# A change to a kernel

A Trainium2 kernel in raw Bass. Each change is traced through the code before it is run; then its result is given, and at the end why.

## The inputs

From the reference program:

~~~python
kernel_name = 'mk_gnn_preln_d1_gnn_r16_673c24'
~~~

The reference program's inputs, by name, type and shape:

~~~text
x: float32 [1024, 512]
src: int32 [16384]
dst: int32 [16384]
L0_gnn_cond: float32 [16, 256, 512]
L0_gnn_bn_w: float32 [512]
L0_gnn_bn_b: float32 [512]
L0_gnn_gcn_in_w: float32 [512, 512]
L0_gnn_gcn_in_b: float32 [512]
L0_gnn_gcn_out_w: float32 [512, 512]
L0_gnn_gcn_out_b: float32 [512]
L0_gnn_Wq: float32 [4, 512, 512]
L0_gnn_Wk: float32 [4, 512, 512]
L0_gnn_Wv: float32 [4, 512, 512]
L0_gnn_Wo: float32 [4, 512, 512]
L0_gnn_ln2_w: float32 [4, 512]
L0_gnn_ln2_b: float32 [4, 512]
L0_gnn_ln3_w: float32 [4, 512]
L0_gnn_ln3_b: float32 [4, 512]
L0_gnn_geglu_w: float32 [4, 512, 4096]
L0_gnn_geglu_b: float32 [4, 4096]
L0_gnn_ffo_w: float32 [4, 2048, 512]
L0_gnn_ffo_b: float32 [4, 512]
~~~

## The kernel

This version passes the check below. Parts that the changes do not touch are left out, as marked.

~~~python
import concourse.bass as bass
from concourse import mybir
from contextlib import ExitStack
def gnn_preln_kernel(
    nc: bass.Bass,
    x: bass.AP,
    src: bass.AP,
    dst: bass.AP,
    condT: bass.AP,
    pieces: bass.AP,
    cols: bass.AP,
    rows: bass.AP,
    out: bass.AP,
):
# ... lines 15 to 24 left out
    NT, KC = N // P, D // P
    GROUPS = condT.shape[0]
# ... lines 27 to 31 left out
    DRAM_FIRST, DRAM_LAYER = 10, 32
    L = (pieces.shape[0] - DRAM_FIRST) // DRAM_LAYER
    UNITS = GROUPS * PAIRS
    MG = 8
    PIECES = 28
    FIRST_PIECES = 6
    BLOCKS = 7
    STEPS = 7
    SETS = 2 * (MG - 1)
# ... lines 41 to 45 left out
    LAST_PIECE = FIRST_PIECES + PIECES * L - 2
# ... lines 47 to 68 left out
    assert NT == GROUPS and L * 32 == 128 and FLUSH * FLUSHES == CHUNKS + NT - 1 and CHUNKS == P
# ... lines 70 to 73 left out
    with ExitStack() as ctx:
# ... lines 75 to 128 left out
        (h,), (oh_s, oh_d, iota0, iota1, shift, minus, before, ones16, ind, ge, per_col, need_row) = overlay(
            [("h", [P, NT, D], f32)],
            [("oh_s", [P, RING, P], f16), ("oh_d", [P, RING, HALF], f16), ("iota0", [P, SLOTS + 1], f16),
             ("iota1", [P, HALF], f16), ("shift", [P, HALF], f16), ("minus", [P, P], f16),
             ("before", [P, P], f16), ("ones16", [P, P], f16), ("ind", [P, NT, P], f16),
             ("ge", [P, SLOTS], f16), ("per_col", [P, NT], f16), ("need_row", [P, P], f16)])
        (w_hi,), (_, dig_h, xs_a), (wk_hi, wv_hi, t1_s, t2_s), (_, raw0) = overlay(
            [("w_hi", [P, 4, KC, D], f32r)],
            [("over_wq_hi", [P, KC, D], f32), ("dig_h", [P, NT, HALF], f32), ("xs_a", [P, NT // 2, D], f32)],
            [("wk_hi", [P, 2, BLOCKS, 256], f32r), ("wv_hi", [P, 2, BLOCKS, 256], f32r),
             ("t1_s", [P, 2, M], f32), ("t2_s", [P, 2, M], f32)],
            [("over_wk_hi", [P, 2, BLOCKS, 256], f32), ("raw0", [P, 2, 1024], f32)])
        (w_lo,), (_, dig_l, xs_b), (wk_lo, wv_lo, kv_12, kv_21), (_, wq_first) = overlay(
            [("w_lo", [P, 4, KC, D], f32r)],
            [("over_wq_lo", [P, KC, D], f32), ("dig_l", [P, NT, HALF], f32), ("xs_b", [P, NT // 2, D], f32)],
            [("wk_lo", [P, 2, BLOCKS, 256], f32r), ("wv_lo", [P, 2, BLOCKS, 256], f32r),
             ("kv_12", [P, 2, 256], f32), ("kv_21", [P, 2, 256], f32)],
            [("over_wk_lo", [P, 2, BLOCKS, 256], f32), ("wq_first", [P, KC, D], f32)])
        (at_hi,), (far,), (cb, qbd01_b), xT3 = overlay(
            [("at_hi", [P, NT, N], f32r)],
            [("far", [P, 2, RING, P], f32)],
            [("cb", [P, BLOCKS, 2, 2, M], f32r), ("qbd01_b", [P, 2, 2, 2, P], f32r)],
# ... lines 151 to 171 left out
        (d_low, d_high), (xs_hi,), (xT2_hi, xT2_lo), (wo_hi, wo_lo), (_, wo_raw), (f0_hi, f0_lo) = overlay(
            [("d_low", [P, CHUNKS, 32], f16), ("d_high", [P, 32, CHUNKS], f16)],
            [("xs_hi", [P, NT, D], f32r)],
            [("xT2_hi", [P, KC, HALF], f32r), ("xT2_lo", [P, KC, HALF], f32r)],
# ... lines 176 to 178 left out
        (xs_lo,), (z3,), (f1_hi, f1_lo) = overlay(
            [("xs_lo", [P, NT, D], f32r)],
            [("z3", [P, NT, D], f32)],
# ... lines 182 to 250 left out
        cb_s = nc.dram_tensor("cb_s", [GROUPS, BLOCKS, P, 4 * M], f32, kind="Internal").ap()
# ... lines 252 to 279 left out
        c_hi, c_lo, c_sum = sem("c_hi"), sem("c_lo"), sem("c_sum")
# ... lines 281 to 293 left out
        z2_ok, t2_mm, full2_ok, x2_hi_ok, x2_ok = (sem("z2_ok"), sem("t2_mm"), sem("full2_ok"),
                                                   sem("x2_hi_ok"), sem("x2_ok"))
        q_mm, q_ok, qb_hi_ok, qb_ok, qb_zero = (sem("q_mm"), sem("q_ok"),
# ... lines 297 to 312 left out
        def bits(ap):
            return ap.bitcast(f32)
# ... lines 315 to 324 left out
        KEYS, VALUES = 0, 1
# ... lines 326 to 345 left out
        def cond_block_bits(j):
            return bits(cb[:, j].rearrange("p a k m -> p (a k m)"))
# ... lines 348 to 369 left out
        def loads(l, r):
            before_it = (1, 1)[r % 2] + l * len([n for n in PLAIN_PIECES if n % 2 == r % 2])
            here = PLAIN_PIECES + (KEY_PIECE if l == L - 1 else [])
# ... lines 373 to 377 left out
        def down_bank(q, t):
            c = t // 4 if q < MG - 1 else 1 - t // 4
            return set_banks(min(q + 1, MG - 1), c)[t % 4]
# ... lines 381 to 384 left out
        def x_block(n, tiles):
            row, col = {11: (0, 0), 12: (0, 1), 21: (1, 0), 22: (1, 1)}[n]
            return z3[:, 4 * col + tiles.start:4 * col + tiles.stop, 256 * row:256 * row + 256]
# ... lines 388 to 396 left out
        FIRST = 4
        z2_first = [flat(o_full[:, :, :]), full[:, 0, :], full[:, 1, :], flat(pe_[:, :, :])]
        first_stats, first_mv = x_stats[:, 0:FIRST, :], x_mv[:, 0:FIRST, :]
        first_veps, first_rstd = x_veps[:, 0:FIRST], x_veps[:, FIRST:2 * FIRST]
        FIRST_BANK = (4, 5, 6, 7)
        T2_ORDER = (0, 1, 2, 3), (0, 1, 3, 2)
        def t2_place(use, k):
            return FIRST * use + T2_ORDER[use].index(k)
        def t2_bank(use, k):
            return S_BANK if use and k == 3 else FIRST_BANK[k]
        def q_of(t):
            return z3[:, t, :]
        @block.sync
        def _(sp):
# ... lines 411 to 439 left out
            sp.dma_start(pick_s, bits(pick0[:, :, :].rearrange("p t n -> p (t n)"))).then_inc(low_out, 16)
            sp.dma_start(low_s, bits(lo_c0[0:PICKS, :])).then_inc(low_out, 16)
# ... lines 442 to 444 left out
            for j in range(BLOCKS):
                sp.wait_ge(c_lo, j + 1)
# ... lines 447 to 449 left out
            def counts_back(n):
                s = TAIL_ORDER[2 * n]
                sp.dma_start(bits(at_hi[:, s:s + 2, :].rearrange("p t n -> p (t n)")), at_s[:, s * N:(s + 2) * N])\
                    .then_inc(at_in[n], 16)
            def layer(l, first=False, last=False):
# ... lines 455 to 463 left out
                sp.wait_ge(q_mm, 2 * FIRST * l + 2 * FIRST)
                load_whole(wo_raw, (pieces[8], pieces[9]) if first else (pieces[base - 3], pieces[base - 1]))
                if first:
                    for g in range(1, GROUPS):
                        for j in range(BLOCKS):
                            sp.wait_ge(c_lo, BLOCKS * g + j + 1)
                            sp.dma_start(cb_s[g, j], cond_block_bits(j)).then_inc(cb_out, 16)
                        if g + 1 < GROUPS:
                            load_raw(g + 1)
                else:
                    for g in range(1, GROUPS):
                        load_blocks(g, range(BLOCKS), STEPS * kv_set(l, g - 1, VALUES))
# ... lines 476 to 489 left out
                for q in range(MG):
                    load_piece(DOWN_PIECE[q], 30 if q == MG - 1 else 2 + 4 * q)
                    if q + 1 < MG:
# ... lines 493 to 501 left out
                sp.wait_ge(h_bias, GROUPS * l + GROUPS)
                sp.dma_start(bias_row[:, :], rows[bass.ds(2 + l, 1), :].partition_broadcast(P)).then_inc(row_in, 16)
                sp.wait_ge(w_ok, FIRST_PIECES + PIECES * l + DOWN_PIECE[MG - 1] + 1)
                if not last:
# ... lines 506 to 510 left out
                    load_blocks(0, range(BLOCKS), None)
                else:
                    sp.wait_ge(block_mm, 7 * (SETS - 1) * L)
                    sp.dma_start(bits(pick1[:, :, :].rearrange("p t n -> p (t n)")), pick_s).then_inc(low_in, 16)
                    sp.dma_start(bits(lo_c1[0:PICKS, :]), low_s).then_inc(low_in, 16)
                    for n in range(NT // 2):
                        counts_back(n)
            for l in range(L):
                layer(l, first=(l == 0), last=(l == L - 1))
# ... lines 520 to 528 left out
            sp.wait_ge(raw_in, 16 * GROUPS)
            sp.wait_ge(cb_out, 16 * BLOCKS * GROUPS)
# ... lines 531 to 533 left out
        def _(pool):
# ... lines 535 to 560 left out
            def w_low(n, slot, hi, lo):
                pool.wait_ge(w_hi_ok, n + 1)
                pool.tensor_tensor(lo, stage[:, slot, :], bits(hi), ALU.subtract).then_inc(w_ok, 1)
# ... lines 564 to 589 left out
            def zero_q():
                for place in (qbd01_a, qbd23, qbd01_b):
                    pool.memset(bits(place[:, :, :, :, :].rearrange("p a b c n -> p (a b c n)")), 0.0)\
                        .then_inc(qb_zero, 1)
            def first_rsqrt(use):
                pool.wait_ge(first_ln, (2 * FIRST + 1) * (use + 1))
                pool.tensor_tensor(first_rstd, first_veps, mhalf[:, 0:FIRST], ALU.pow).then_inc(first_rs, 1)
            def attn_low(kind, k, l):
                n = attn_piece(kind, k, l)
                hi, lo = attn_place(0, kind, k), attn_place(1, kind, k)
                pool.wait_ge(w_hi_ok, n + 1)
                pool.tensor_tensor(lo[:, 0:3, :], stage[:, n % 2, 256:1024].rearrange("p (b n) -> p b n", n=256),
                                   bits(hi[:, 0:3, :]), ALU.subtract)
                pool.tensor_tensor(lo[:, 3:7, :], sums_s[:, :, :], bits(hi[:, 3:7, :]), ALU.subtract)\
                    .then_inc(w_ok, 1)
            def cond_sum(g, n):
# ... lines 606 to 613 left out
                else:
                    pool.wait_ge(c_sum, 4 * g + 2)
                    pool.wait_ge(c_lo, BLOCKS * g + 1)
                pool.tensor_tensor(out, a, b, ALU.subtract).then_inc(c_sum, 1)
            def cond_low(g, j):
                pool.wait_ge(c_hi, BLOCKS * g + j + 1)
                pool.tensor_tensor(cb[:, j, 1], cond_source(g, j), bits(cb[:, j, 0]), ALU.subtract).then_inc(c_lo, 1)
            def wq_low(l, half):
# ... lines 622 to 624 left out
                pool.tensor_tensor(flat(wq_lo[:, k, :]), flat(raw[:, k, :]), flat(bits(wq_hi[:, k, :])),
                                   ALU.subtract).then_inc(whole_ok, 1)
            def wo_low(l, half):
                k = slice(2 * half, 2 * half + 2)
                pool.wait_ge(whole_hi_ok, 4 * l + half + 3)
                pool.tensor_tensor(flat(wo_lo[:, k, :]), flat(wo_raw[:, k, :]), flat(bits(wo_hi[:, k, :])),
                                   ALU.subtract).then_inc(whole_ok, 1)
            def kv_low(l, t, kind, n):
                pool.wait_ge(kv_hi, 3 * kv_set(l, t, kind) + n + 1)
                pool.tensor_tensor(kv_place(1, kind, *KV_LATER[n]), kv_temp(n), bits(kv_place(0, kind, *KV_LATER[n])),
                                   ALU.subtract).then_inc(kv_ok, 1)
# ... lines 636 to 648 left out
            first_sums()
            pool.wait_ge(a_low, NT + 1)
            attn_low(KEYS, 0, 0)
            for n in range(3):
                cond_sum(0, n)
            attn_low(KEYS, 1, 0)
            for half in range(2):
                wq_low(0, half)
            cond_low(0, 0)
            cond_sum(0, 3)
# ... lines 659 to 672 stand in the diff
                    for ks in (slice(0, 2), slice(2, KC)):
                        last = pool.tensor_tensor(xT3_lo[t // 4][:, ks, r],
                                                  z3[:, t, :].rearrange("p (k n) -> p k n", n=P)[:, ks, :],
                                                  bits(xT3_hi[t // 4][:, ks, r]), ALU.subtract)
                    last.then_inc(x3_ok, 1)
                def f_low(q, s, half, c):
                    pool.wait_ge(f_hi_ok, 32 * l + 4 * q + s + 1)
                    pool.tensor_tensor(f_lo[q % 2][:, c, half * HALF:(half + 1) * HALF], ff[:, s % 2, :],
                                       bits(f_hi[q % 2][:, c, half * HALF:(half + 1) * HALF]),
                                       ALU.subtract).then_inc(f_ok, 1)
# ... lines 683 to 685 left out
                def ahead_low(q):
                    if l < L - 1:
                        attn_low(KEYS, q, l + 1)
# ... lines 689 to 693 left out
                def set_low(q, c):
                    r = set_piece(q, c)
                    hi, lo = set_place(0, c), set_place(1, c)
                    full_set = (q, c) == (1, 0)
                    if not full_set:
                        pool.wait_ge(s_ok, 4 * (short_set(l, q, c) + 1))
                    pool.wait_ge(a_hi_ok, SETS * l + 2 * (q - 1) + c + 1)
                    pool.tensor_tensor(lo[:, 0:3, :], stage[:, r % 2, 256:1024].rearrange("p (b n) -> p b n", n=256),
                                       bits(hi[:, 0:3, :]), ALU.subtract)
                    pool.wait_ge(w_hi_ok, FIRST_PIECES + PIECES * l + r + 1)
                    if full_set:
                        pool.tensor_tensor(lo[:, A21, :], stage[:, r % 2, 0:256], bits(hi[:, A21, :]),
                                           ALU.subtract).then_inc(w_ok, 1)
# ... lines 707 to 727 stand in the diff
                        cond_sum(1, n)
                def value_units(t):
                    g, last = t + 1, t == GROUPS - 1
                    if l == 0 and not last:
                        cond_low(g, 0)
                        cond_sum(g, 3)
                        cond_low(g, 1)
                    if last:
                        up_low(0)
                        up_low(1)
                    kv_low(l, t, VALUES, 0)
                    kv_low(l, t, VALUES, 1)
                    if l == 0 and not last:
                        cond_low(g, 2)
                        cond_low(g, 3)
                    if last:
                        x3_low(0)
                        x3_low(1)
                def key_units(t):
                    g, last = t + 1, t == GROUPS - 1
                    kv_low(l, t, VALUES, 2)
                    if l == 0 and not last:
                        cond_low(g, 4)
                    if t and not last:
                        rsqrt(GROUPS * l + t - 1)
                    if l == 0 and not last:
                        cond_low(g, 5)
                        cond_low(g, 6)
                    if t == 0:
                        wo_low(l, 0)
                    if not last:
                        kv_low(l, t + 1, KEYS, 0)
                        kv_low(l, t + 1, KEYS, 1)
                    if t == 0:
                        wo_low(l, 1)
                    if not last:
                        kv_low(l, t + 1, KEYS, 2)
                    if l == 0 and t < GROUPS - 2:
                        for n in range(3):
                            cond_sum(g + 1, n)
                for t in range(GROUPS):
                    value_units(t)
                    key_units(t)
                for t in (NT - 2, NT - 1):
                    rsqrt(GROUPS * l + t)
# ... lines 773 to 780 left out
                for q in range(1, MG):
# ... lines 782 to 787 left out
                    if q + 1 < MG:
# ... lines 789 to 791 left out
                    if q + 1 < MG:
# ... lines 793 to 796 left out
                if l < L - 1:
                    attn_low(VALUES, 0, l + 1)
# ... lines 799 to 802 left out
        def _(act):
# ... lines 804 to 806 left out
            def cond_high(g, j):
                if j == 0:
                    wait_apart(act, raw_in, 16 * g + 16)
                    if g:
                        wait_apart(act, cb_out, 16 * BLOCKS * g)
# ... lines 812 to 814 left out
            def attn_high(kind, k, l):
                n = attn_piece(kind, k, l)
                hi = attn_place(0, kind, k)
                wait_apart(act, attn_in[n % 2], attn_count(kind, k, l))
                act.activation(hi[:, 0:3, :], stage[:, n % 2, 256:1024].rearrange("p (b n) -> p b n", n=256), ACT.Copy)
                act.wait_ge(wa_sum, 4 * attn_number(kind, k, l) + 4)
                act.activation(hi[:, 3:7, :], sums_s[:, :, :], ACT.Copy).then_inc(w_hi_ok, 1)
# ... lines 822 to 917 left out
            def a_digits(f):
# ... lines 919 to 933 left out
                if f == 2:
                    for t in range(2, NT):
                        high(t)
                    for half in range(2):
                        r = slice(half * NT // 2, (half + 1) * NT // 2)
                        act.wait_ge(a_hi, r.stop)
                        act.dma_start(at_s[:, r.start * N:r.stop * N], bits(at_hi[:, r, :].rearrange("p t n -> p (t n)")))\
# ... lines 941 to 976 left out
            attn_high(KEYS, 1, 0)
# ... lines 978 to 984 left out
            for j in range(4, BLOCKS):
                cond_high(0, j)
            for l in range(L):
# ... lines 988 to 1006 left out
                def cond_block(t, j):
                    act.wait_ge(step_mm, STEPS * kv_set(0, t, VALUES) + j + 1)
                    cond_high(t + 1, j)
                def first_x2_high(use, k):
                    act.wait_ge(full2_ok, 2 * FIRST * l + t2_place(use, k) + 1)
                    act.activation(xT2_hi[:, k, :], z3[:, FIRST * use + k, :], ACT.Copy).then_inc(x2_hi_ok, 1)
                def q_copy(use, p):
                    act.wait_ge(q_mm, 2 * FIRST * l + FIRST * use + p + 1)
                    act.activation(z3[:, FIRST * use:FIRST * use + FIRST, p * P:(p + 1) * P],
                                   ps[:, FIRST_BANK[p], :].rearrange("d (t n) -> d t n", n=P), ACT.Copy, scale=Q_SCALE)\
                        .then_inc(q_ok, 1)
                def q_high(t, i):
                    act.wait_ge(q_ok, 2 * FIRST * l + FIRST * (t // FIRST) + FIRST)
# ... lines 1020 to 1033 left out
                def x3_full(t):
                    wait_apart(act, t3_mm, NT * l + t + 1)
                    for k in range(KC):
                        last = act.activation(z3[:, t, k * P:(k + 1) * P],
# ... lines 1038 to 1041 left out
                def x3_high(t):
                    act.wait_ge(full3_ok, NT * l + t + 1)
                    act.activation(xT3_hi[t // 4][:, :, t % 4 * P:(t % 4 + 1) * P],
                                   z3[:, t, :].rearrange("p (k n) -> p k n", n=P), ACT.Copy)\
# ... lines 1046 to 1067 left out
                def value_units(t):
                    u, last = UNITS * l + PAIRS * t, t == GROUPS - 1
                    ahead = l == 0 and not last
                    exp_of(u)
                    kv_first(t, VALUES)
# ... lines 1073 to 1081 left out
                    kv_11_high(t, VALUES)
                    pT_high(u)
                    exp_of(u + 1)
                    kv_high(t, VALUES, 0)
# ... lines 1086 to 1088 left out
                    kv_high(t, VALUES, 1)
# ... lines 1090 to 1094 left out
                    kv_high(t, VALUES, 2)
                    if t:
                        o_high(GROUPS * l + t - 1)
# ... lines 1098 to 1101 left out
                def key_units(t):
                    u, last = UNITS * l + PAIRS * t + 2, t == GROUPS - 1
# ... lines 1104 to 1131 left out
                        x3_high(4)
                    pT_high(u + 1)
                    if not last:
                        kv_high(t + 1, KEYS, 2)
                    else:
                        x3_high(5)
                act.activation(exp_table[:, :], mhalf[:, 0:1], ACT.Exp)
                kv_first(0, KEYS)
                for k in range(KC):
                    first_x2_high(0, k)
# ... lines 1142 to 1154 stand in the diff
                for i in range(2):
                    q_high(0, i)
                if l == 0:
                    attn_high(VALUES, 1, 0)
                for p in range(PAIRS):
                    q_copy(1, p)
                for t in range(GROUPS):
                    value_units(t)
                    key_units(t)
                o_high(GROUPS * l + GROUPS - 1)
# ... lines 1165 to 1173 left out
                def ahead_high(q):
                    act.wait_ge(u_mm, 6 * l + 4)
                    if l < L - 1:
                        attn_high(KEYS, q, l + 1)
                    else:
                        piece_high(KEY_PIECE[q], gcn_place(0, q))
                def blocks_high(q, c):
                    r = set_piece(q, c)
                    wait_apart(act, set_in[c], 64 * ((MG - 1) * l + q))
# ... lines 1183 to 1195 left out
                def t_high(n, part):
                    if (n, part) == (1, 0):
                        act.wait_ge(wo_mm, GROUPS * l + GROUPS)
# ... lines 1199 to 1248 left out
                for q in range(1, MG):
# ... lines 1250 to 1260 left out
                    if q + 1 < MG:
                        blocks_high(q + 1, 0)
                    set_gelu(q, 1, 0)
                    if q + 1 < MG:
                        sums_high(q + 1, 0)
                    f_high(q, 2, 1, 1)
                    set_gelu(q, 1, 1)
                    f_high(q, 3, 0, 1)
                    if q + 1 < MG:
                        blocks_high(q + 1, 1)
                        sums_high(q + 1, 1)
                    if q in KEYS_IN:
                        ahead_high(KEYS_IN.index(q))
                wait_apart(act, block_mm, 7 * (short_set(l, MG - 1, 1) + 1))
# ... lines 1275 to 1281 stand in the diff
            act.wait_ge(qb_zero, 2 * L + 2)
            for t in range(NT):
                act.wait_ge(x_in[t // (NT // 2)], 32)
                act.activation(z_end(t), x_end(t), ACT.Identity, scale=x_rstd[:, t:t + 1], bias=x_nm[:, t:t + 1])\
                    .then_inc(x_end_ok, 1)
            for n in range(NT):
                act.wait_ge(agg_mm, NT + n + 1)
                act.activation(yT_of(0, n), ps[:, n, :], ACT.Copy).then_inc(y_hi, 1)
        @block.vector
        def _(dve):
# ... lines 1292 to 1384 left out
            def attn_sums(kind, k, l):
                n, at = attn_piece(kind, k, l), 4 * attn_number(kind, k, l)
                a21, a11, a12, a22 = (stage[:, n % 2, 256 * m:256 * m + 256] for m in range(4))
                s1, s2, s3, s4 = (sums_s[:, m, :] for m in range(4))
                wait_apart(dve, attn_in[n % 2], attn_count(kind, k, l))
                dve.wait_ge(w_ok, n)
                dve.tensor_tensor(s1, a21, a22, ALU.add).then_inc(wa_sum, 1)
                dve.tensor_tensor(s3, a11, a21, ALU.subtract).then_inc(wa_sum, 1)
                dve.wait_ge(wa_sum, at + 1)
                dve.tensor_tensor(s2, s1, a11, ALU.subtract).then_inc(wa_sum, 1)
                dve.wait_ge(wa_sum, at + 3)
                dve.tensor_tensor(s4, a12, s2, ALU.subtract).then_inc(wa_sum, 1)
            def xs_low(t):
                dve.wait_ge(xs_hi_ok, t + 1)
                dve.scalar_tensor_tensor(xs_lo[:, t, :], ps[:, 4 + t % 4, :], dinv[:, t:t + 1], bits(xs_hi[:, t, :]),
                                         ALU.mult, ALU.subtract).then_inc(xs_lo_ok, 1)
            def gcn_low(n):
                dve.wait_ge(w_hi_ok, n + 1)
                dve.tensor_tensor(gcn_place(1, n), stage[:, n, :], bits(gcn_place(0, n)), ALU.subtract).then_inc(w_ok, 1)
# ... lines 1404 to 1410 left out
            def y_low(k):
# ... lines 1412 to 1416 left out
                dve.tensor_tensor(yT_lo[:, k, :], y_place(k), bits(yT_hi[:, k, :]), ALU.subtract).then_inc(y_lo, 1)
# ... lines 1418 to 1498 left out
            def at_low(t):
                dve.wait_ge(a_hi, t + 1)
                dve.scalar_tensor_tensor(at_lo[:, t, :], at16[:, t, :], FLUSHES * MID_LOW,
                                         bits(at_hi[:, t, :]), ALU.add, ALU.subtract).then_inc(a_lo, 1)
# ... lines 1503 to 1523 left out
            def take_picked(use, n):
                dve.wait_ge(pick_mm, 3 * use + n + 1)
                out = lo_c[use][0:PICKS, (n - 1) * HALF:n * HALF] if n else xs_c[use][0:PICKS, :]
                dve.tensor_copy(out, ps[0:PICKS, NT - 1, :]).then_inc(picked, 1)
# ... lines 1528 to 1538 left out
            for t in range(3, NT):
                add_last(t)
            for t in range(2):
                at_low(t)
            dve.wait_ge(a_hi, NT)
            dve.tensor_scalar(heavy[:, :], rows_sum[:, :], HEAVY, None, ALU.is_ge).then_inc(heavy_ok, 1)
            at_low(2)
            dve.wait_ge(order_mm, 1)
            dve.wait_ge(heavy_ok, 1)
            dve.scalar_tensor_tensor(seat[:, :], ps[:, NT - 1, 0:NT], 1.0, heavy[:, :], ALU.add, ALU.mult)\
                .then_inc(seat_ok, 1)
# ... lines 1550 to 1558 stand in the diff
                    dve.wait_ge(x1_ok, NT + t + 1)
                    dve.scalar_tensor_tensor(h[:, t, :], ps[:, t, :], dinv[:, t:t + 1], z_end(t),
                                             ALU.mult, ALU.add).then_inc(res_ok, 1)
                else:
                    dve.wait_ge(agg_mm, t + 1)
                    dve.scalar_tensor_tensor(h[:, t, :], ps[:, t, :], dinv[:, t:t + 1], bias_row[:, :],
                                             ALU.mult, ALU.add).then_inc(gcn_ok, 1)
            def hs_low(t):
                dve.wait_ge(xs_hi_ok, NT + TAIL_ORDER.index(t) + 1)
                dve.scalar_tensor_tensor(hs_lo[:, t, :], h[:, t, :], dinv[:, t:t + 1], bits(xs_hi[:, t, :]),
                                         ALU.mult, ALU.subtract).then_inc(xs_lo_ok, 1)
            def y_end_low(n):
                dve.wait_ge(y_hi, KC + n + 1)
                dve.tensor_tensor(yT_of(1, n), ps[:, n, :], bits(yT_of(0, n)), ALU.subtract).then_inc(y_lo, 1)
            def gcn_end():
# ... lines 1574 to 1578 left out
                take_picked(1, 0)
                dve.wait_ge(row_in, 16 * (L + 3))
# ... lines 1581 to 1591 left out
            def first_stats_of(use, t):
                dve.bn_stats(first_stats[:, t, :], h[:, FIRST * (use % 2) + t, :]).then_inc(first_ln, 1)
            def first_aggregates(use):
                dve.wait_ge(first_ln, (2 * FIRST + 1) * use + FIRST)
                for t in range(FIRST):
                    dve.bn_aggr(first_mv[:, t, :], first_stats[:, t, :]).then_inc(first_ln, 1)
                dve.wait_ge(first_ln, (2 * FIRST + 1) * use + 2 * FIRST)
                dve.tensor_scalar(first_veps, first_mv[:, :, 1], EPS, None, ALU.add).then_inc(first_ln, 1)
            def first_z2(use, tiles):
                if tiles[0] == 0:
                    dve.wait_ge(first_rs, use + 1)
                if use % 2:
                    dve.wait_ge(t2_mm, FIRST * use)
                for t in tiles:
                    dve.tensor_scalar(z2_first[t], h[:, FIRST * (use % 2) + t, :], first_mv[:, t, 0:1], first_rstd[:, t:t + 1],
# ... lines 1607 to 1612 left out
            for t in range(1, FIRST):
# ... lines 1614 to 1619 left out
            first_z2(0, range(FIRST))
            dve.wait_ge(gcn_ok, NT)
            for l in range(L):
# ... lines 1623 to 1634 left out
                def kv_11_low(t, kind):
                    dve.wait_ge(kv_11_hi, kv_set(l, t, kind) + 1)
                    dve.tensor_tensor(kv_place(1, kind, 0, 0), kv_bank(A_BANK), bits(kv_place(0, kind, 0, 0)),
                                      ALU.subtract).then_inc(kv_11, 1)
                def kv_late(t, kind, which):
                    n = kv_set(l, t, kind)
                    bank, other = ((C_BANK, kv_2), (B_BANK, kv_5), (B_BANK, kv_2))[which]
                    dve.wait_ge(step_mm, STEPS * n + 5 + which)
                    dve.wait_ge(kv_sum, 5 * n + 2)
                    dve.tensor_tensor(wide(kv_temp(which)), ps[:, bank, :], wide(other[:, :, :]), ALU.add)\
                        .then_inc(kv_sum, 1)
                def first_x2_full(use, k):
                    wait_apart(dve, t2_mm, 2 * FIRST * l + t2_place(use, k) + 1)
                    dve.tensor_scalar(z3[:, FIRST * use + k, :], ps[:, t2_bank(use, k), :],
                                      cols_sb[:, bass.ds(COL["ln2_w"] + KC * l + k, 1)],
                                      cols_sb[:, bass.ds(COL["ln2_b"] + KC * l + k, 1)],
                                      ALU.mult, ALU.add).then_inc(full2_ok, 1)
                def first_x2_low(use, k):
                    wait_apart(dve, full2_ok, 2 * FIRST * l + t2_place(use, k) + 1)
                    dve.wait_ge(x2_hi_ok, 2 * FIRST * l + t2_place(use, k) + 1)
                    dve.tensor_tensor(xT2_lo[:, k, :], z3[:, FIRST * use + k, :], bits(xT2_hi[:, k, :]), ALU.subtract)\
                        .then_inc(x2_ok, 1)
                def q_low(t, i):
                    dve.wait_ge(qb_hi_ok, kv_set(l, t, i) + 1)
                    for e in range(2):
                        r = slice(64 * e, 64 * e + 64)
                        last = dve.tensor_tensor(
                            qbd(1, t, 2 * i)[r, :, :, r],
                            q_of(t)[r, 2 * i * P:2 * i * P + 2 * P].rearrange("d (p b n) -> d p b n", p=2, b=2),
                            bits(qbd(0, t, 2 * i)[r, :, :, r]), ALU.subtract)
                    last.then_inc(qb_ok, 1)
# ... lines 1666 to 1675 left out
                def o_low(g):
                    dve.wait_ge(o_hi_ok, g + 1)
                    dve.tensor_tensor(oT_lo[:, :, :], o_full[:, :, :], bits(oT_hi[:, :, :]), ALU.subtract)\
                        .then_inc(o_ok, 1)
# ... lines 1680 to 1686 left out
                def pT_low(u):
                    dve.wait_ge(pT_hi_ok, u + 1)
                    dve.tensor_tensor(pT[:, u % 2, :, 1, :], ps[:, T_BANK, :].rearrange("p (c n) -> p c n", n=P),
                                      bits(pT[:, u % 2, :, 0, :]), ALU.subtract)\
                        .then_inc(pT_ok, 1)
                def residual(g, k):
                    dve.wait_ge(wo_mm, GROUPS * l + g + 1)
                    dve.tensor_tensor(h[:, g, :], h[:, g, :], ps[:, Y_BANK, :], ALU.add).then_inc(h_att, 1)
                    wait_apart(dve, h_att, GROUPS * l + g + 2)
                    norm_stats(k, [h[:, g, :]])
                def z3_of(g, k):
                    norm_wait(k)
                    dve.tensor_scalar(z3[:, g, :], h[:, g, :], mv[:, 0:1], rstd[:, 0:1],
                                      ALU.subtract, ALU.mult).then_inc(z3_ok, 1)
                def add_bias(g):
                    dve.wait_ge(z3_ok, GROUPS * l + g + 1)
                    dve.tensor_tensor(h[:, g, :], h[:, g, :], bias_row[:, :], ALU.add).then_inc(h_bias, 1)
                def x3_low(t):
                    r = slice(t % 4 * P, (t % 4 + 1) * P)
                    wait_apart(dve, x3_hi_ok, NT * l + t + 1)
                    wait_apart(dve, x3_ok, 2 + NT * l + t)
                    dve.tensor_tensor(xT3_lo[t // 4][:, :, r], z3[:, t, :].rearrange("p (k n) -> p k n", n=P),
                                      bits(xT3_hi[t // 4][:, :, r]), ALU.subtract).then_inc(x3_ok, 1)
                def value_units(t):
                    u = UNITS * l + PAIRS * t
                    softmax(u)
                    kv_two(t, VALUES)
# ... lines 1714 to 1756 stand in the diff
                        x3_low(3)
# ... lines 1758 to 1768 stand in the diff
                kv_two(0, KEYS)
# ... lines 1770 to 1796 stand in the diff
                    value_units(t)
                    key_units(t)
                def value_bias(q, c):
                    return cols_sb[:, bass.ds(COL["geglu_b"] + 32 * l + 2 * q + c, 1)]
                def mlp_step(s):
                    n = 32 * l + s
                    dve.wait_ge(f_ok, n + 1)
                    dve.wait_ge(gel_ok, n + 1)
                    dve.scalar_tensor_tensor(ff[:, s % 2, :], ps[:, step_bank(0, 0, s, 0), :], value_bias(0, s % 2),
                                             gel[:, s % 2, :], ALU.add, ALU.mult).then_inc(ff_ok, 1)
# ... lines 1807 to 1814 left out
                def t_low(n, part):
                    wait_apart(dve, t_hi_ok, 7 * l + 3 * part + {1: 1, 3: 2, 2: 3}[n])
                    dve.tensor_tensor(t_split(1, n, T_TILES[part]), t_whole(n, T_TILES[part]),
                                      bits(t_split(0, n, T_TILES[part])), ALU.subtract).then_inc(t_lo_ok, 1)
                def t4_low():
                    wait_apart(dve, t_hi_ok, 7 * l + 7)
                    dve.tensor_tensor(t_split(1, 4, slice(0, 4)), t_whole(4, slice(0, 4)),
                                      bits(t_split(0, 4, slice(0, 4))), ALU.subtract).then_inc(t_lo_ok, 1)
                def weight_sums(q, c):
# ... lines 1824 to 1829 left out
                    wait_apart(dve, set_in[c], 64 * ((MG - 1) * l + q))
# ... lines 1831 to 1872 left out
                def add_down(q, tiles):
                    for t in tiles:
# ... lines 1875 to 1877 left out
                        if l == L - 1 or q < MG - 1:
                            continue
                        if 1 <= t <= FIRST:
                            wait_apart(dve, h_ffo, 64 * l + 64 - NT + t)
                            first_stats_of(2 * l + 2, t - 1)
                        if t == FIRST:
                            first_aggregates(2 * l + 2)
                        if t >= NT - 2:
                            first_z2(2 * l + 2, range(2) if t == NT - 2 else range(2, FIRST))
                add_bias(NT - 2)
                x3_low(NT - 2)
                t_sums(0, (1,))
                residual(NT - 1, GROUPS * l + NT - 1)
                z3_of(NT - 1, GROUPS * l + NT - 1)
# ... lines 1892 to 1894 left out
                x3_low(NT - 1)
# ... lines 1896 to 1910 left out
                for q in range(1, MG):
                    if q > 1:
                        set_first(q, 0)
                        set_last(q, 0)
                    set_first(q, 1)
                    if q + 1 < MG:
                        weight_sums(q + 1, 0)
                    set_last(q, 1)
                    add_down(q - 1, range(3))
                    if q + 1 < MG:
                        weight_sums(q + 1, 1)
# ... lines 1922 to 1929 stand in the diff
                wait_apart(dve, h_ffo, 64 * l + 64)
            gcn_end()
        @block.tensor
        def _(pe):
            def product(bank, steps, first=True, last=True):
                n = len(steps)
                for i, (l_hi, l_lo, r_hi, r_lo) in enumerate(steps):
                    pe.matmul(bank, l_hi, r_hi, start=(first and i == 0), stop=False)
                    pe.matmul(bank, l_hi, r_lo, start=False, stop=False)
                    end = pe.matmul(bank, l_lo, r_hi, start=False, stop=(last and i == n - 1))
# ... lines 1940 to 2124 left out
            for l in range(L):
                def kv_step(t, kind, j):
                    n = kv_set(l, t, kind)
                    if kind == KEYS and l == 0:
                        pe.wait_ge(c_lo, BLOCKS * t + j + 1)
                    elif kind == KEYS and j in (0, 4):
                        pe.wait_ge(cb_in[j // 4], (64, 48)[j // 4] * (GROUPS * (l - 1) + t + 1))
                    if j == 0 and n:
                        pe.wait_ge(kv_11, n)
                    elif j == 1 and n:
                        pe.wait_ge(kv_sum, 5 * n)
                    elif j == 3:
                        pe.wait_ge(kv_p1, n + 1)
                    elif j == 4:
                        pe.wait_ge(kv_sum, 5 * n + 2)
                    elif j == 6:
                        pe.wait_ge(kv_sum, 5 * n + 4)
                    bank = (A_BANK, B_BANK, C_BANK, A_BANK, C_BANK, B_BANK, B_BANK)[j]
                    fresh, w = j in (0, 1, 2, 5), STEP_WEIGHTS[j]
                    for i in range(2):
                        to = ps[:, bank, 256 * i:256 * i + 256]
                        for k in range(2):
                            if kind == KEYS:
                                r = slice(i * P, (i + 1) * P)
                                l_hi, l_lo = wk_hi[:, k, w, r], wk_lo[:, k, w, r]
                                r_hi, r_lo = cb[:, j, 0, k, :], cb[:, j, 1, k, :]
                            else:
                                r = slice(i * P, (i + 1) * P)
                                l_hi, l_lo = cb[:, j, 0, k, r], cb[:, j, 1, k, r]
                                r_hi, r_lo = wv_hi[:, k, w, :], wv_lo[:, k, w, :]
                            pe.matmul(to, l_hi, r_hi, start=(fresh and i == 0 and k == 0), stop=False,
                                      skip_group_check=True)
                            pe.matmul(to, l_hi, r_lo, start=False, stop=False, skip_group_check=True)
                            last = pe.matmul(to, l_lo, r_hi, start=False, stop=(k == 1), skip_group_check=True)
                    last.then_inc(step_mm, 1)
# ... lines 2160 to 2182 left out
                def pv_product(u, t, p):
                    n = kv_set(l, t, VALUES)
# ... lines 2185 to 2205 left out
                def first_t2(use, ks=range(KC)):
                    pe.wait_ge(z2_ok, 2 * FIRST * l + FIRST * use + FIRST)
                    for k in ks:
                        if use and k < 3:
                            pe.wait_ge(q_ok, 2 * FIRST * l + k + 1)
# ... lines 2211 to 2214 left out
                        for t in range(FIRST):
# ... lines 2216 to 2218 left out
                def q_product(use, p):
                    if p == 0:
                        pe.wait_ge(x2_ok, 2 * FIRST * l + FIRST * use + FIRST)
                    if p == 0 and use == 0:
                        pe.wait_ge(whole_ok, 4 * l + 2)
                    if p == 3 and use:
                        pe.wait_ge(q_ok, 2 * FIRST * l + FIRST)
                    r = slice(p * P, (p + 1) * P)
                    product(ps[:, FIRST_BANK[p], :], [(wq_hi[:, k, r], wq_lo[:, k, r], xT2_hi[:, k, :], xT2_lo[:, k, :])
                                                      for k in range(KC)]).then_inc(q_mm, 1)
                def wo_product(g):
                    pe.wait_ge(o_ok, g + 1)
                    if g == GROUPS * l:
# ... lines 2232 to 2234 left out
                def t3(t):
# ... lines 2236 to 2238 left out
                    for k in range(KC):
                        last = pe.transpose(ps[:, T3_BANK[t], k * P:(k + 1) * P], z3[:, t, k * P:(k + 1) * P],
# ... lines 2241 to 2310 left out
                def value_units(t):
                    u, last = UNITS * l + PAIRS * t, t == GROUPS - 1
                    kv_step(t, VALUES, 0)
                    kv_step(t, VALUES, 1)
                    if t:
                        pv_product(u - 2, t - 1, 2)
                    kv_step(t, VALUES, 2)
                    kv_step(t, VALUES, 3)
# ... lines 2319 to 2322 left out
                    kv_step(t, VALUES, 4)
                    kv_step(t, VALUES, 5)
                    if t:
                        pv_product(u - 1, t - 1, 3)
                    kv_step(t, VALUES, 6)
                    p_transpose(u + 1)
                    s_product(u + 2, t, 2)
                def key_units(t):
                    u, last = UNITS * l + PAIRS * t + 2, t == GROUPS - 1
                    if not last:
                        kv_step(t + 1, KEYS, 0)
                        kv_step(t + 1, KEYS, 1)
                    pv_product(u - 2, t, 0)
                    if t:
                        wo_product(GROUPS * l + t - 1)
                    if not last:
                        kv_step(t + 1, KEYS, 2)
                        kv_step(t + 1, KEYS, 3)
# ... lines 2341 to 2347 left out
                    if not last:
                        kv_step(t + 1, KEYS, 4)
                        kv_step(t + 1, KEYS, 5)
                    pv_product(u - 1, t, 1)
                    if not last:
                        kv_step(t + 1, KEYS, 6)
# ... lines 2354 to 2360 left out
                        s_product(u + 2, t + 1, 0)
                    else:
                        pv_product(u + 1, t, 3)
                pe.wait_ge(w_ok, attn_piece(KEYS, 1, l) + 1)
                for j in range(2):
                    kv_step(0, KEYS, j)
                first_t2(0)
                for j in range(2, 5):
                    kv_step(0, KEYS, j)
                for p in range(3):
# ... lines 2371 to 2379 stand in the diff
                pe.wait_ge(w_ok, attn_piece(VALUES, 1, l) + 1)
                for t in range(GROUPS):
                    value_units(t)
                    key_units(t)
                def down_product(q):
                    pe.wait_ge(w_ok, FIRST_PIECES + PIECES * l + DOWN_PIECE[q] + 1)
                    pe.wait_ge(f_ok, 2 + 32 * l + 4 * q + 4)
                    if q < MG - 1:
                        pe.wait_ge(ff_ok, 32 * l + 4 * q + 6)
                    for t in range(NT):
                        if q == MG - 1 and t < 4:
                            pe.wait_ge(h_ffo, 64 * l + 8 * q - 3 + t)
                        elif q < MG - 1 and t == 4:
# ... lines 2393 to 2401 left out
                wo_product(GROUPS * l + GROUPS - 1)
# ... lines 2403 to 2417 left out
                for q in range(2, MG):
# ... lines 2419 to 2421 left out
                down_product(MG - 1)
# ... lines 2423 to 2435 left out
            for banks in (range(KC), range(KC, spare)):
                for s in early:
                    pe.wait_ge(at_in[early.index(s) // 2], 16)
                    scaled(s, 0)
                    for n in banks:
                        pe.wait_ge(h_ffo, 64 * L - NT + n + 1)
# ... lines 2442 to 2446 left out
            pe.wait_ge(h_ffo, 64 * L)
# ... lines 2448 to 2473 left out
def _arrays(inputs):
# ... lines 2475 to 2477 left out
    P, L = 128, a["Wq"].shape[0]
    def square(w):
        return list(w.reshape(2, 2, P, D).transpose(0, 2, 1, 3).reshape(2, P, 1024))
    attention = [[square(a[n][l]) for n in ("Wq", "Wk", "Wv", "Wo")] for l in range(L)]
    attention.append([square(a["gcn_out_w"])] * 4)
    pieces = square(a["gcn_in_w"]) + [p for m in attention[0] for p in m]
    for l in range(L):
# ... lines 2485 to 2510 left out
~~~

## The check

Each version is built for the chip and then run in the instruction-level simulator with its race detector on. The run must end, and the outputs must be finite and agree with the reference within bounds. A version can fail by a data race, a semaphore race, a deadlock, NaN or inf, wrong values, a read of memory that it has not written, or a refusal by the build. The simulator fills memory that was never written with NaN and refuses most reads of bytes that still belong to an earlier tile. The race detector takes semaphore waits and drains, with what follows from them, as order. Queue order serves between TensorE's matmuls and transposes, except in the row-tile case below; on another engine it does not order a compute instruction's write after an earlier compute instruction's read, whatever the distance. It also counts as data races, when nothing orders them, two engines on one PSUM bank and 32-partition quadrant, reads included; two matmuls from different row tiles of one tiling mode into one bank and quadrant; and two Pool instructions in which different Q7 cores both read or both write the same 16 partitions, the cores being counted from each operand's start partition. A wait on an engine's compute instruction covers its earlier compute instructions. Most reads of SBUF or PSUM bytes last written under another tensor's name are refused, padding included.

## Change 1, to the kernel above

~~~diff
--- before.py
+++ after.py
@@ -659,14 +659,12 @@
             cond_low(0, 1)
             first_rsqrt(0)
             pool.wait_ge(z2_ok, FIRST)
-            for j in range(2, BLOCKS):
+            for j in range(2, 5):
+                cond_low(0, j)
+            pool.wait_ge(x2_ok, FIRST)
+            for j in range(5, BLOCKS):
                 cond_low(0, j)
             for l in range(L):
-                def first_x2_low(use, k):
-                    pool.wait_ge(full2_ok, 2 * FIRST * l + t2_place(use, k) + 1)
-                    pool.wait_ge(x2_hi_ok, 2 * FIRST * l + t2_place(use, k) + 1)
-                    pool.tensor_tensor(xT2_lo[:, k, :], z3[:, FIRST * use + k, :], bits(xT2_hi[:, k, :]), ALU.subtract)\
-                        .then_inc(x2_ok, 1)
                 def x3_low(t):
                     r = slice(t % 4 * P, (t % 4 + 1) * P)
                     pool.wait_ge(x3_hi_ok, NT * l + t + 1)
@@ -707,21 +705,18 @@
                     else:
                         pool.tensor_tensor(lo[:, 3:7, :], sums_s[:, :, :], bits(hi[:, 3:7, :]),
                                            ALU.subtract).then_inc(w_ok, 1)
-                for k in range(2):
-                    first_x2_low(0, k)
-                kv_low(l, 0, KEYS, 0)
                 first_rsqrt(2 * l + 1)
                 pool.wait_ge(z2_ok, 2 * FIRST * l + 2 * FIRST)
                 if l == 0:
                     pool.wait_ge(agg_mm, NT)
                     pool.wait_ge(low_out, 32)
+                kv_low(l, 0, KEYS, 0)
                 zero_q()
-                for k in range(2):
-                    first_x2_low(1, k)
+                pool.wait_ge(x2_ok, 2 * FIRST * l + 2 * FIRST)
+                if l == 0:
+                    attn_low(VALUES, 0, 0)
                 for n in range(1, 3):
                     kv_low(l, 0, KEYS, n)
-                if l == 0:
-                    attn_low(VALUES, 0, 0)
                 attn_low(VALUES, 1, l)
                 if l == 0:
                     for n in range(3):
@@ -1142,13 +1137,15 @@
                 kv_11_high(0, KEYS)
                 q_copy(0, 0)
                 kv_high(0, KEYS, 0)
-                for p in range(1, 3):
-                    q_copy(0, p)
+                q_copy(0, 1)
                 if l == 0:
-                    attn_high(VALUES, 0, 0)
-                q_copy(0, 3)
+                    act.wait_ge(c_lo, BLOCKS)
+                attn_high(VALUES, int(l > 0), l)
+                q_copy(0, 2)
+                act.wait_ge(q_mm, 2 * FIRST * l + FIRST)
                 for k in T2_ORDER[1]:
                     first_x2_high(1, k)
+                q_copy(0, 3)
                 for n in range(1, 3):
                     kv_high(0, KEYS, n)
                 act.wait_ge(qb_zero, 3 * l + 3)
@@ -1275,7 +1272,6 @@
                 if l < L - 1:
                     attn_high(VALUES, 0, l + 1)
                     wq_high(l + 1)
-                    attn_high(VALUES, 1, l + 1)
             for t in TAIL_ORDER:
                 act.wait_ge(h_ffo, 64 * L - NT + t + 1)
                 act.activation(xs_hi[:, t, :], h[:, t, :], ACT.Identity, scale=dinv[:, t:t + 1]).then_inc(xs_hi_ok, 1)
@@ -1550,9 +1546,10 @@
             pick_rows()
             for t in range(3, NT):
                 at_low(t)
+            for n in range(2):
+                take_picked(0, n)
             attn_sums(KEYS, 1, 0)
-            for n in range(3):
-                take_picked(0, n)
+            take_picked(0, 2)
             def gcn_out(use, t):
                 if use:
                     dve.wait_ge(g_mm, NT + t + 1)
@@ -1714,43 +1711,46 @@
                     if t > 1:
                         add_bias(t - 2)
                     if t:
+                        q_low(t, 1)
                         o_part(u - 2, 2)
                     kv_five(t, VALUES)
                     kv_11_low(t, VALUES)
+                    pT_low(u)
                     maxima(u + 1)
                     kv_late(t, VALUES, 0)
                     softmax(u + 1)
                     kv_late(t, VALUES, 1)
-                    pT_low(u)
                     if t:
                         o_part(u - 1, 3)
-                        q_low(t, 1)
                     kv_late(t, VALUES, 2)
+                    pT_low(u + 1)
                     maxima(u + 2)
-                    pT_low(u + 1)
                 def key_units(t):
                     u, last = UNITS * l + PAIRS * t + 2, t == GROUPS - 1
+                    if last:
+                        o_low(GROUPS * l + t - 1)
                     softmax(u)
-                    if t:
+                    if t and not last:
                         o_low(GROUPS * l + t - 1)
                     if not last:
                         kv_two(t + 1, KEYS)
                     o_part(u - 2, 0)
                     if not last:
+                        q_low(t + 1, 0)
                         kv_five(t + 1, KEYS)
                     if t:
                         residual(t - 1, GROUPS * l + t - 1)
                     if not last:
                         kv_11_low(t + 1, KEYS)
+                    pT_low(u)
+                    if t:
+                        z3_of(t - 1, GROUPS * l + t - 1)
                     maxima(u + 1)
                     if not last:
                         kv_late(t + 1, KEYS, 0)
                     softmax(u + 1)
                     if not last:
                         kv_late(t + 1, KEYS, 1)
-                    pT_low(u)
-                    if t:
-                        z3_of(t - 1, GROUPS * l + t - 1)
                     o_part(u - 1, 1)
                     if last:
                         x3_low(2)
@@ -1758,11 +1758,11 @@
                         o_part(u, 2)
                         x3_low(4)
                     else:
-                        q_low(t + 1, 0)
                         kv_late(t + 1, KEYS, 2)
+                    pT_low(u + 1)
+                    if not last:
                         maxima(u + 2)
-                    pT_low(u + 1)
-                    if last:
+                    else:
                         o_part(u + 1, 3)
                         x3_low(5)
                         o_low(GROUPS * l + t)
@@ -1770,27 +1770,28 @@
                 for k in range(KC):
                     first_x2_full(0, k)
                 kv_five(0, KEYS)
-                for k in range(2, KC):
+                for k in range(KC):
                     first_x2_low(0, k)
                 kv_11_low(0, KEYS)
                 kv_late(0, KEYS, 0)
                 for t in range(FIRST):
                     first_stats_of(2 * l + 1, t)
                 first_aggregates(2 * l + 1)
+                attn_sums(VALUES, int(l > 0), l)
                 first_z2(2 * l + 1, range(FIRST))
-                if l == 0:
-                    attn_sums(VALUES, 0, 0)
                 for k in T2_ORDER[1][:3]:
                     first_x2_full(1, k)
-                kv_late(0, KEYS, 1)
+                for k in T2_ORDER[1][:2]:
+                    first_x2_low(1, k)
                 first_x2_full(1, 2)
                 for k in T2_ORDER[1][2:]:
                     first_x2_low(1, k)
-                kv_late(0, KEYS, 2)
-                for i in range(2):
-                    q_low(0, i)
+                for n in range(1, 3):
+                    kv_late(0, KEYS, n)
+                q_low(0, 0)
                 if l == 0:
                     attn_sums(VALUES, 1, 0)
+                q_low(0, 1)
                 maxima(UNITS * l)
                 dve.wait_ge(row_in, 16 * l + 48)
                 for t in range(GROUPS):
@@ -1922,8 +1923,6 @@
                     elif l < L - 1:
                         attn_sums(VALUES, 0, l + 1)
                     add_down(q - 1, range(3, NT))
-                    if q == MG - 1 and l < L - 1:
-                        attn_sums(VALUES, 1, l + 1)
                     if q in KEYS_IN and l < L - 1:
                         attn_sums(KEYS, KEYS_IN.index(q), l + 1)
                 add_down(MG - 1, range(NT))
@@ -2371,9 +2370,9 @@
                     q_product(0, p)
                 first_t2(1, T2_ORDER[1][:3])
                 q_product(0, 3)
-                kv_step(0, KEYS, 5)
                 first_t2(1, T2_ORDER[1][3:])
-                kv_step(0, KEYS, 6)
+                for j in range(5, BLOCKS):
+                    kv_step(0, KEYS, j)
                 for p in range(PAIRS):
                     q_product(1, p)
                 s_product(UNITS * l, 0, 0)
~~~

### Trace

1. The diff, in order.
- Pool prologue: `cond_low(0, j)` split at 5, with `pool.wait_ge(x2_ok, FIRST)` between the parts; Pool's `first_x2_low` removed.
- Pool layer start: `kv_low(l, 0, KEYS, 0)` moves behind the z2 wait; `x2_ok` wait for 8l+8 added; `attn_low(VALUES, 0, 0)` moves ahead of kv_low 1, 2.
- ACT layer start: values weights, `c_lo` and `q_mm` waits, `q_copy(0, 3)` moved; VALUES 1 for l>0 moves from the previous layer's end.
- DVE: `take_picked` around `attn_sums(KEYS, 1, 0)`; `q_low`, `pT_low`, `o_low`, `z3_of` moved inside units; all `first_x2_low` on DVE; VALUES 1 sums moved likewise.
- PE: kv_step 5 moves behind the last `first_t2(1, ...)`.

2. Does the new Pool wait close a cycle at l=0? Pool runs cond_low 0 to 4, giving `c_lo` 5, then waits `x2_ok` 4. PE needs `c_lo` j+1 for key step j, so steps 0 to 4 run with 5. DVE does kv_two, four `first_x2_full`, kv_five, then four `first_x2_low`. Steps 2 to 4 are on PE ahead of q_product. `x2_ok` 4 needs neither step 5 nor 6. The high parts for j=4..6 are issued by ACT before its layer loop, so Pool then finishes `c_lo` 7. The split at 5 gives PE the count that its steps 0 to 4, ahead of q_product, wait for.

3. SP has `sp.wait_ge(c_lo, j + 1)` for all seven blocks, so it stalls until `x2_ok` 4. Does anything behind it feed that count? The printed later part loads Wo after `q_mm` 8. The VALUES piece is consumed by `attn_sums(VALUES, 0, 0)`, which follows the use-0 lows on DVE. The printed lines give no backward edge.

4. Are the x2 counts right with one producer? Use 0 places are 0..3. Use 1 order (0,1,3,2) gives places 4..7. DVE issues lows 0,1, then full k=2, then lows 3,2: the waits on `full2_ok` and `x2_hi_ok` are 5,6,7,8, in order. `x2_ok` ends at 8 per layer, and PE waits 8l+4 and 8l+8. All increments now come from DVE alone, so no two engines share that count.

5. Can PE, ACT and DVE block each other in the first pass? PE: steps 0 to 4, q_product 0,1,2, t2(1) for 0,1,3, q_product(0,3), t2(1) for 2, steps 5, 6, q_product(1). The t2 for k=0,1 needs `q_ok` 1, 2, and ACT issues `q_copy(0, 0)` and `q_copy(0, 1)` before the weights. ACT then waits `c_lo` 7, reachable by step 2. Its VALUES 0 needs wa_sum, which DVE gives before `first_z2(1)` without waiting for ACT's later work. `q_copy(0, 2)` follows, so t2 for k=2 gets `q_ok` 3.

6. ACT's `q_mm` wait for 4 needs q_product(0,3), which stands before t2 for k=2. ACT then makes highs 0,1,3,2. DVE makes its lows and reaches kv_late 1, which needs `step_mm` 6 from step 5. Step 6 needs `kv_sum` 5n+4: kv_five leaves 2, late 0 gives 3, late 1 gives 4. PE has issued t2 for k=2 before step 5, so DVE's `first_x2_full(1, 2)` is fed. No cycle. `q_copy(0, 3)` supplies `q_ok` 4 for t2-bank reuse by `q_product(1, 3)`.

7. Overwrites of xT2: `first_x2_high(1, k)` overwrites xT2_hi that q_product(0,*) reads. `q_mm` 8l+4 covers all four, and PE waited `x2_ok` 4, so DVE's reads of xT2_hi are done too. xT2_lo is overwritten by DVE only after `x2_hi_ok`, incremented by ACT past that wait. z3 tiles 0..3 are overwritten by q_copy only after `q_mm`, hence after all lows. The order holds.

8. At l=0 xT2_lo lies on xs_hi. DVE writes all of it after `gcn_out`, whose `agg_mm` waits follow PE's reads and whose last wait is `gcn_ok` NT. Closed.

9. Does wv_hi destroy raw0? `wv_hi` starts where `raw0` starts (both behind 14336 bytes). ACT formerly got here through Pool's x2 lows; now it is `act.wait_ge(c_lo, BLOCKS)`. Pool's cond_low 6 and all its earlier raw0 reads precede that count, and Pool waited `c_hi` 7, so ACT's own reads are covered. `wq_first` lies under wv_lo: attn_low waits `w_hi_ok` 5, from ACT past `c_lo` 7, which follows Pool's wq_low. Closed.

10. Values numbering. l=0: VALUES 0 is piece 4, needing `w_ok` 4 from KEYS 1. VALUES 1 is piece 5: its sums wait `w_ok` 5, from `attn_low(VALUES, 0, 0)`, which Pool runs after `x2_ok` 8 and before kv_low 1. DVE has then issued every low. ACT's `attn_high(VALUES, 1, 0)` does not need q_low(0,1). For l>0 VALUES 1 remains after VALUES 0 and before the layer's own pieces on DVE, ACT and Pool, so sums, `w_hi_ok` and `w_ok` keep order.

11. Pool's delayed kv_low 0 waits for ACT `kv_high(0, KEYS, 0)`, fed by late 0. `first_z2(2l+1)` needs only rsqrt and t2_mm, so `z2_ok` does not need kv_low. zero_q still follows `agg_mm` NT and `low_out` 32.

12. pT moves: ACT prints `kv_11_high`, `pT_high(u)`, `exp_of(u + 1)` in value_units, so pT_low(u) before maxima(u+1) agrees with that order. In value_units PE has p_transpose(u+1) before s_product(u+2), matching pT_low(u+1) before maxima(u+2). In the last key unit, o_low before softmax needs o_high, issued at the end of ACT value_units. Good.

13. q_low(t,1) before kv_five and q_low(t+1,0) before kv_five(KEYS) need q_high in time. The ACT calls for t>0 are left out; nothing printed puts them behind a dependency on kv_five. For z3_of before maxima(u+1), Pool's rsqrt follows kv_low VALUES 2 and, at l=0, cond_low 4. ACT's position of cond_block 4 is left out too. For t=7 rsqrt(6) follows key_units(7), which holds only that kv_low. A cycle here is possible but not shown.

14. take_picked(0,0) and (0,1) ahead of attn_sums(KEYS,1,0) wait pick_mm 1 and 2. The PE lines are left out; the DVE work feeding the picks (`pick_rows`, at_low) stands earlier.

15. No printed access lacks an order, and the counts close. The riskiest new access is ACT writing wv_hi over raw0, closed by `act.wait_ge(c_lo, BLOCKS)`. The residue is a hang from unseen ACT placement in step 13. The forecast is a pass.

Verdict before the run: it passes the check (chance of passing: 71 in 100).

### Result

The version passed the check. It also gave the right result on a Trainium2 chip.

## Why change 1 passed

A near version failed with a data race:

~~~text
RaceCondition: Single-core race (core 0)
WRITE(xT2_hi) without proper synchronization with prior op READ(xT2_hi) which is PE instruction #913, but this WRITE is only synchronized with PE instructions through #902.
Prior Instruction I-16833 :  PE Matmult out=[dt.float32@ps_set+3584:[[4096, 128], [1, 512]]] in=[dt.float32r@xT2_hi_set:[[2048, 128], [1, 512]], dt.float32r@wq_lo_set+384:[[2048, 128], [1, 128]]] start_tensor_calc=False stop_tensor_calc=False tile_size=(128, 128) tile_position=(0, 0) 
[cut]
~~~

From that version to this one:

~~~diff
--- before.py
+++ after.py
@@ -1143,8 +1143,8 @@
                 attn_high(VALUES, int(l > 0), l)
                 q_copy(0, 2)
-                for k in T2_ORDER[1][:3]:
+                act.wait_ge(q_mm, 2 * FIRST * l + FIRST)
+                for k in T2_ORDER[1]:
                     first_x2_high(1, k)
                 q_copy(0, 3)
-                first_x2_high(1, 2)
                 for n in range(1, 3):
                     kv_high(0, KEYS, n)
@@ -1747,7 +1747,4 @@
                         z3_of(t - 1, GROUPS * l + t - 1)
                     maxima(u + 1)
-                    if last:
-                        x3_low(2)
-                        x3_low(3)
                     if not last:
                         kv_late(t + 1, KEYS, 0)
@@ -1757,4 +1754,6 @@
                     o_part(u - 1, 1)
                     if last:
+                        x3_low(2)
+                        x3_low(3)
                         o_part(u, 2)
                         x3_low(4)
~~~

The tightest new place is ACT's overwrite of `xT2_hi` by `first_x2_high(1, k)` while PE may still read the use-0 contents. `q_product(0, p)` reads every `xT2_hi[:, k, :]` for each of p = 0..3. PE issues `first_t2(1, T2_ORDER[1][:3])` before `q_product(0, 3)`, so `full2_ok` for k = 0, 1, 3 can be reached while that fourth product has not run.

In this version ACT first executes `act.wait_ge(q_mm, 2 * FIRST * l + FIRST)`. The fourth product's increment meets it, so all four products have finished reading.

The near version lacked that wait. It wrote k = 0, 1, 3 after `q_copy(0, 2)`, which waits only for the third product, and k = 2 after `q_copy(0, 3)`. Its message names a write of `xT2_hi` against a PE read in a matmul with `wq_lo_set+384`. Columns 384 onward are the p = 3 slice, so the unprotected reader is `q_product(0, 3)`. The write is likely one of those three activations; the message does not name it. The near version also differed in where `x3_low(2)` and `x3_low(3)` stand, which does not touch `xT2_hi`.

The trace in hindsight. The forecast was right. Step 7 decided it: "`q_mm` 8l+4 covers all four" names the order that the near version lacked.

Step 6 holds in "`q_copy(0, 3)` supplies `q_ok` 4 for t2-bank reuse by `q_product(1, 3)`". That copy frees bank 7, where the use-0 t2 for k = 3 had also been placed, and `q_product(1, 3)` waits `pe.wait_ge(q_ok, 2 * FIRST * l + FIRST)` before writing `FIRST_BANK[3]`; the t2 for k = 2 waits `q_ok` 3, and use-1 k = 3 goes to `S_BANK`, so no use-1 t2 is placed in `FIRST_BANK[3]`.

Steps 5, 13 and 14 rested partly on left-out lines. The pass settles, for the simulator, the possible cycles of step 13 and the pick order of step 14.

To carry over. When a refill of an operand buffer moves earlier than the copy of the last product that reads it, check that the writer waits, itself or through another engine's wait, on that last product's own count or a later compute instruction of its engine, since a wait on an earlier product does not cover the later reads.
